# A change to a kernel

A Trainium2 kernel in raw Bass. Each change is traced through the code before it is run; then its result is given, and at the end why.

## The inputs

From the reference program:

~~~python
kernel_name = 'mk_adaln_attn_ffn_d2_seqx_r4_74af43'
~~~

The reference program's inputs, by name, type and shape:

~~~text
x: float32 [4, 512, 512]
fside_BxSxS_0: float32 [4, 512, 512]
cond_512: float32 [4, 128]
L0_cond_w: float32 [512]
L0_cond_u: float32 [512]
L0_attn_in_proj_w: float32 [2320, 512]
L0_attn_conv_w: float32 [1280, 4]
L0_attn_conv_b: float32 [1280]
L0_attn_dt_bias: float32 [16]
L0_attn_A_log: float32 [16]
L0_attn_D_skip: float32 [16]
L0_attn_norm_w: float32 [1024]
L0_attn_out_proj_w: float32 [512, 1024]
L0_cond2_w: float32 [512]
L0_cond2_u: float32 [512]
L0_ffn_gate_w: float32 [8, 512]
L0_ffn_gate_b: float32 [8]
L0_ffn_w1: float32 [8, 1024, 512]
L0_ffn_b1: float32 [8, 1024]
L0_ffn_w2: float32 [8, 512, 512]
L0_ffn_b2: float32 [8, 512]
L1_cond_w: float32 [512]
L1_cond_u: float32 [512]
L1_attn_w_q: float32 [512, 2048]
L1_attn_w_kv: float32 [512, 1024]
L1_attn_w_dense: float32 [2048, 512]
L1_cond2_w: float32 [512]
L1_cond2_u: float32 [512]
L1_ffn_gate_w: float32 [1408, 512]
L1_ffn_up_w: float32 [1408, 512]
L1_ffn_down_w: float32 [512, 1408]
L1_ffn_gate_s: float32 [1408]
L1_ffn_up_s: float32 [1408]
L1_ffn_down_s: float32 [512]
~~~

## The kernel

This version passes the check below. Parts that the changes do not touch are left out, as marked.

~~~python
from contextlib import ExitStack
import numpy as np
import concourse.bass as bass
from concourse import mybir
F32, F32R, BF16, I32 = mybir.dt.float32, mybir.dt.float32r, mybir.dt.bfloat16, mybir.dt.int32
ALU, ACT, AX = mybir.AluOpType, mybir.ActivationFunctionType, mybir.AxisListType
P = 128
BATCH, T, C = 4, 512, 512
KC = C // P
TB = T // P
N_GATES = 4
TILES = BATCH * KC
EXP30 = float(np.exp(np.float32(30.0)))
HEADS_M, HD, D_IN = 16, 64, 1024
# ... lines 15 to 23 left out
TOKENS = BATCH * T
NT = TOKENS // P
NBLK = (2 * TOKENS + E * (P - 1)) // P
# ... lines 27 to 52 left out
G_MAMBA = 4
G_MOE = 1 + G_MAMBA * BATCH
# ... lines 55 to 63 left out
def network(nc, xT, fT, condT, cols_d, rows_d, w_in_d, w_out_d, moe_d, gw_d, bias_d, rc_d, att_d, ffn_d, outT):
    g_dram = nc.dram_tensor("gates", (N_GATES * TILES, P, T), F32, kind="Internal").ap()
    u_dram = nc.dram_tensor("u_tok", (TOKENS, C), F32, kind="Internal").ap()
    y_dram = nc.dram_tensor("y_slot", (NBLK * P, C), F32, kind="Internal").ap()
# ... lines 68 to 70 left out
    with ctx:
        def sem(name):
            return ctx.enter_context(nc.semaphore(name))
        def sb(name, shape, dt=F32, stack=ctx):
            return stack.enter_context(nc.sbuf_tensor(name, shape, dt))
        XT = sb("XT", [P, KC, BATCH * T])
# ... lines 77 to 91 left out
        pos_i = sb("pos_i", [P, 2, NT], I32)
        we = sb("we", [P, 2, NT])
# ... lines 94 to 97 left out
        bank = [ctx.enter_context(nc.psum_tensor(f"bank{i}", [P, 512], F32)) for i in range(8)]
# ... lines 99 to 106 left out
        g_v = sb("g_v", [P, 4, T], F32, gs_)
        g_eu = sb("g_eu", [P, 2, T], F32, gs_)
        g_s = sb("g_s", [P, 2, 2, T], F32, gs_)
        with ExitStack() as s:
            w_out = sb("w_out", [P, XC, C], F32, s)
            um = sb("um", [P, KC, T], F32, s)
            xa = sb("xa", [P, XC, T], F32, s)
            xdt = sb("xdt", [P, TB, D_IN], F32, s)
# ... lines 115 to 133 left out
            eps_c = sb("eps_c", [P, 1], F32, s)
        acc = [lm[:, 0, 0, :], lm[:, 0, 1, :]]
        tz = lm[:, 1, :, :]
# ... lines 137 to 143 stand in the diff
            ug = sb("ug", [P, 3, C], F32, s)
            bu_hi = sb("bu_hi", [P, KC, P], F32R, s)
            bu_lo = sb("bu_lo", [P, KC, P], F32R, s)
            m_t = sb("m_t", [P, I_MOE], F32, s)
            m_y = sb("m_y", [P, I_MOE], F32, s)
            by_hi = sb("by_hi", [P, KC, P], F32R, s)
            by_lo = sb("by_lo", [P, KC, P], F32R, s)
            m_o = sb("m_o", [P, 2, C], F32, s)
            bias_u = sb("bias_u", [P, 3, 2 * I_MOE], F32, s)
            idx = sb("idx", [P, NBLK], I32, s)
            idx_now = sb("idx_now", [P, 3], I32, s)
            tab = sb("tab", [P, 4, NBLK + 1], I32, s)
        bias_dn = g_v[:, 0:2, :]
        with ExitStack() as s:
            sb("pad_m", [P, 3, MOE_W], F32, s)
            uf1 = sb("uf1", [P, BATCH, KC, T], F32, s)
            rc = sb("rc", [P, N_RC], F32, s)
            e_hi = sb("e_hi", [P, 2, NBLK + 1], F32, s)
            lg, ex, gt, eq, pre, wx, sel1, sel2, posm, incl, excl, rtmp = (sb(f"rt{i}", [P, NT, E], F32, s) for i in range(12))
            mx8 = sb("mx8", [P, NT, 8], F32, s)
            r4 = sb("r4", [P, 2, NT], F32, s)
            nb = sb("nb", [P, 3, E], F32, s)
            posf = sb("posf", [P, 3, 2, NT], F32, s)
# ... lines 167 to 169 left out
            with ExitStack() as s2:
                ut = sb("ut", [P, 4, C], F32, s2)
            with ExitStack() as s2:
                oh_r = sb("oh_r", [P, 2 * NT, P], BF16, s2)
                oh_j = sb("oh_j", [P, 2 * NT, NBLK], F32, s2)
                oh_v = sb("oh_v", [P, 2 * NT, 2, NBLK], BF16, s2)
        gs_.close()
        with ExitStack() as s:
# ... lines 178 to 189 left out
            with ExitStack() as s2:
                aw_hi = sb("aw_hi", [P, ATT_W], F32R, s2)
                aw_lo = sb("aw_lo", [P, ATT_W], F32R, s2)
                with ExitStack() as s3:
                    og = sb("og", [P, TB, 2, C], F32, s3)
# ... lines 195 to 215 left out
        loaded, x_loaded, w_loaded = sem("loaded"), sem("x_loaded"), sem("w_loaded")
# ... lines 217 to 219 left out
        g_out = [sem(f"g_out{i}") for i in range(3)]
# ... lines 221 to 223 left out
        g_fetched = [sem(f"g_fetched{b}") for b in range(BATCH)]
# ... lines 225 to 236 left out
        out_done, x_added = sem("out_done"), sem("x_added")
        last_tanh, last_u, ut_T = sem("last_tanh"), sem("last_u"), sem("ut_T")
        ut_copied = [sem(f"ut_copied{i}") for i in range(2)]
        ut_stored = [sem(f"ut_stored{i}") for i in range(4)]
# ... lines 241 to 270 left out
        FIRST, FIRST_DMA = 1, 16
# ... lines 272 to 275 left out
        SB = (R0, R1), PJ, (YD, YO)
        BC = SM, EB
        UT, LGP, SPARE = bank[4:7], bank[7], bank[0]
# ... lines 279 to 284 stand in the diff
        PR_AT = [0, 128, 384, 768]
        def tok(b):
            return bass.ds(b * T, T)
# ... lines 288 to 291 left out
        def keep_busy(n, into=SPARE):
            mm = None
            for _ in range(n):
                mm = nc.tensor.matmul(into[:].rearrange("p (a l) -> p a l", a=TB), ident_b[:],
     causal_b[:].unsqueeze(1).to_broadcast([P, TB, P]), start=True, stop=True)
            return mm
# ... lines 298 to 318 left out
        def finish(sp, s, count, per):
            n = 0
            for b in range(BATCH):
                sp.wait_ge(s, count - per * (BATCH - 1 - b))
                sp.dma_start(o_view[:, :, b * T:(b + 1) * T], XT[:, :, b * T:(b + 1) * T]).then_inc(stored, 16)
                n += 16
            sp.wait_ge(stored, n)
        def g_values(s):
            return (g_v[:, 0:2, :], g_v[:, 2:4, :], g_v[:, 2:4, :], a_v[:])[s]
        def g_uses(k, s):
            return k // 2 if s < LATE else k - G_MOE
        def g_load(eng, k, s):
            eng.wait_ge(g_out[min(s, LATE)], g_uses(k, s) * 16 + FIRST_DMA)
            src = fT[bass.ds((k * 2 + G_VEC) % TILES, 2)].rearrange("o p t -> p o t")
            eng.dma_start(g_values(s), src).then_inc(g_in[min(s, LATE)], 16)
        def g_store(eng, k, s):
            eng.wait_ge(g_pool, k * P_PAIR + P_PAIR)
            dst = g_dram[bass.ds(k * 2 + G_VEC, 2)].rearrange("o p t -> p o t")
            eng.dma_start(dst, g_values(s)).then_inc(g_out[min(s, LATE)], 16)
# ... lines 338 to 388 left out
        def gate_inverse(eng, k, s, half=None):
            r = g_tile(s, 1)[2]
            eng.wait_ge(g_pool, k * P_PAIR + P_DENS)
            if half is None:
# ... lines 393 to 396 left out
        def gate_products(eng, k, s, t):
            v, e, ek, eu = g_tile(s, t)
            mult = nc.gpsimd.tensor_tensor
            eng.wait_ge(g_clamped, k * 4 + (2 * t + 2))
            mult(e, ek, v, ALU.mult)
            eng.drain()
            mult(v, eu, v, ALU.mult).then_inc(g_pool, 1)
        def gate_add(eng, k, s, t):
            v, e, ek, eu = g_tile(s, t)
            eng.wait_ge(g_vec, k * V_PAIR + V_SUMS[t])
            nc.gpsimd.tensor_tensor(eu, eu, ek, ALU.add).then_inc(g_pool, 1)
            nc.gpsimd.tensor_tensor(v, v, e, ALU.add).then_inc(g_pool, 1)
        def gate_den_product(eng, k, s):
            (_, d0, _, _), (_, d1, r, _) = g_tile(s, 0), g_tile(s, 1)
            eng.drain()
            eng.wait_ge(g_vec, k * V_PAIR + V_DENS[1])
            nc.gpsimd.tensor_tensor(r, d0, d1, ALU.mult).then_inc(g_pool, 1)
        def gate_result(eng, k, s):
            (v0, d0, _, _), (v1, d1, r, _) = g_tile(s, 0), g_tile(s, 1)
            mult = nc.gpsimd.tensor_tensor
            eng.wait_ge(g_vec, k * V_PAIR + V_PAIR)
            mult(d1, r, d1, ALU.mult)
            mult(d0, r, d0, ALU.mult)
            eng.drain()
# ... lines 421 to 437 stand in the diff
            return trip + G_MOE, LATE
        def pre_values(i):
            return (xdt, state)[i][:, 0, :].rearrange("p (t n) -> p t n", t=2)
        def pre_tile(i, t):
            sums = (xdt, state)[i][:, 1:3, :]
            eu = xdt[:, 3, t * T:(t + 1) * T] if i == 0 else sq[:, t, :]
# ... lines 444 to 446 left out
        def _(sp):
            for counted in (*g_out, gm_fetched):
                sp.sem_inc(counted, FIRST_DMA)
            sp.dma_start(cols[:], cols_d).then_inc(loaded, 16)
            sp.dma_start(condT_s[:], condT).then_inc(loaded, 16)
            sp.dma_start(rows[:], rows_d).then_inc(loaded, 16)
            for i in range(2):
                sp.dma_start(pre_values(i), fT[2 * i:2 * i + 2].rearrange("o p t -> p o t")).then_inc(pre_in, 16)
            sp.dma_start(gw[:], gw_d).then_inc(loaded, 16)
            for k in range(2):
                g_load(sp, k, k)
            for b in range(BATCH):
                sp.dma_start(XT[:, :, b * T:(b + 1) * T], x_view[:, :, b * T:(b + 1) * T]).then_inc(x_loaded, 16)
            def gates(b, last):
                for r in range(G_MAMBA):
                    k, s = mamba_pair(b, r)
                    g_store(sp, k - 1, 1 - s)
                    if last and r == G_MAMBA - 1:
                        sp.wait_ge(g_out[1], FIRST_DMA + 16 * (G_MOE // 2))
                        g_load(sp, G_MOE, LATE)
# ... lines 467 to 469 left out
                if not last:
                    fetch_gate(0, b + 1, um[:], gm_fetched)
                else:
                    for nxt in range(BATCH):
                        fetch_gate(1, nxt, uf1[:, nxt], g_fetched[nxt])
                    g_store(sp, G_MOE - 1, 0)
            def fetch_gate(layer, b, dst, fetched):
                first = TILES * layer + b * KC
                pairs = (first + KC - G_VEC) // 2
                if layer < 2:
                    counts = [pairs // 2, pairs // 2]
                else:
                    counts = [min((pairs + 1) // 2, (G_MOE + 1) // 2), min(pairs // 2, G_MOE // 2), max(pairs - G_MOE, 0)]
                for stored_, n in zip(g_out, counts):
                    sp.wait_ge(stored_, FIRST_DMA + 16 * n)
# ... lines 485 to 489 left out
            sp.wait_ge(x_added, KC * BATCH)
            sp.dma_start(rc[:], rc_d).then_inc(loaded, 16)
# ... lines 492 to 495 left out
            def dn_bias(e):
                if e:
                    sp.wait_ge(dn_bias_in, 16 * e)
                sp.dma_start(bias_dn[:, e % 2, :], bias_d[e][:, 2 * I_MOE:]).then_inc(dn_bias_in, 16)
            def stage(e):
                for p in range(M_PIECES):
# ... lines 502 to 504 left out
                    if p == 0:
                        up_bias(e)
                        if e > 1:
# ... lines 508 to 514 stand in the diff
            for e in range(1, E):
                stage(e)
            sp.wait_ge(w_split, M_PIECES * (E - 1) + 1)
            dn_bias(E - 1)
            sp.wait_ge(dn_done, FIRST + NBLK)
            for i in range(2):
                sp.wait_ge(y_stored[i], FIRST_DMA + 16 * ((NBLK + 1 - i) // 2))
            def att_load(g, part):
# ... lines 523 to 526 left out
            fetch_gate(2, 0, u_g[:, :, 0:T], g_fetched[0])
            g_store(sp, G_ATT - 1, LATE)
# ... lines 529 to 531 left out
            for b in range(1, BATCH):
                fetch_gate(2, b, u_g[:, :, b * T:(b + 1) * T], g_fetched[b])
# ... lines 534 to 540 left out
            def ffn_stage(s, before, par):
                if before is not None:
# ... lines 543 to 545 left out
            for b in range(BATCH):
# ... lines 547 to 549 left out
                fetch_gate(3, b, u_g[:, :, b * T:(b + 1) * T], g_fetched[b])
                if b == BATCH - 2:
                    sp.wait_ge(g_out[LATE], FIRST_DMA + 16 * (N_PAIRS - G_MOE))
# ... lines 553 to 559 left out
        def _(pool):
# ... lines 561 to 580 left out
            def pair_gate(k, s):
                for t in range(2):
                    gate_products(pool, k, s, t)
                for t in range(2):
                    gate_add(pool, k, s, t)
                gate_den_product(pool, k, s)
                gate_result(pool, k, s)
# ... lines 588 to 609 left out
            combine(um[:, 0, :], v0, d1, ALU.mult).then_inc(pre_pool, 1)
            combine(um[:, 1, :], v1, d0, ALU.mult).then_inc(pre_pool, 1)
            pre_add(1, 1)
# ... lines 613 to 619 stand in the diff
                    pool.wait_ge(tu_done, j - 2)
                nc.gpsimd.tensor_copy(idx_now[:, q:q + 1], idx[:, bass.ds(j, 1)])
                pool.drain()
                nc.gpsimd.indirect_dma_start(ug[:, q, :], None, u_dram, bass.IndirectOffsetOnAxis(
                    ap=idx_now[:, q:q + 1], axis=0)).then_inc(gathered[q], 16)
            pool.wait_ge(route_vec, IDX_READY)
            for i in range(4):
# ... lines 627 to 632 stand in the diff
                    gather(trip * MOE_BLOCKS + (3 + i), i % 3)
                ahead(0)
                ahead(1)
                gate_products(pool, k, s, 0)
                gate_products(pool, k, s, 1)
                ahead(2)
                gate_add(pool, k, s, 0)
                ahead(3)
                gate_add(pool, k, s, 1)
                gate_den_product(pool, k, s)
                ahead(4)
                gate_result(pool, k, s)
# ... lines 645 to 652 left out
            def first_outputs():
                pool.wait_ge(dn_done, FIRST + NBLK)
                for i in range(2):
                    pool.wait_ge(y_stored[i], FIRST_DMA + 16 * ((NBLK + 1 - i) // 2))
                for a in range(TB):
                    gather_out(a)
            tail = moe_pair(NBLK // MOE_BLOCKS)
            gate_products(pool, *tail, 0)
            gate_products(pool, *tail, 1)
            gate_add(pool, *tail, 0)
            gate_add(pool, *tail, 1)
            gate_den_product(pool, *tail)
            first_outputs()
            gate_result(pool, *tail)
            for a in range(TB, NT):
                gather_out(a)
            pool.wait_ge(cb_T, NT)
            with pool.Fori(0, GROUPS - 1) as u:
                k = u * 2 + G_ATT
                gate_products(pool, k, ATT, 0)
                att_lo(pool, nc.gpsimd, u + 2, 0)
                gate_products(pool, k, ATT, 1)
                gate_add(pool, k, ATT, 0)
                att_lo(pool, nc.gpsimd, u + 2, 2)
                gate_add(pool, k, ATT, 1)
                gate_den_product(pool, k, ATT)
                gate_result(pool, k, ATT)
                att_lo(pool, nc.gpsimd, u + 2, 1)
                pair_gate(k + 1, ATT)
        @block.scalar
        def _(act):
            for counted in (*y_stored,):
                act.sem_inc(counted, FIRST_DMA)
# ... lines 686 to 688 left out
            act.wait_ge(loaded, 64)
            A(dec0[:], cols[:, COLS["w"]:COLS["w"] + 16], ACT.Exp).then_inc(setup_act, 1)
            act.wait_ge(setup_act, 1)
            A(dec0[:], dec0[:], ACT.Exp, scale=-1.0).then_inc(setup_act, 1)
            A(a_neg[:], rows[:, HEADS_M:2 * HEADS_M], ACT.Exp).then_inc(setup_act, 1)
            act.wait_ge(route_mm, COND_DONE)
            A(tf[:], bank[0][:, 0:BATCH], ACT.Tanh, scale=0.5).then_inc(setup_act, 1)
            def gate(pair, t):
                gate_exps(act, *pair, t)
# ... lines 698 to 709 left out
            def tanh_x(k, b, dst, reused):
                if reused is not None:
                    act.wait_ge(u_ready, FIRST + reused)
                A(dst, XT[:, :, tok(b)], ACT.Tanh, scale=0.5).then_inc(x_tanh, 1)
            act.wait_ge(pre_in, 48)
            for j in range(XC):
                A(w_out[:, j, :], w_out[:, j, :], ACT.Copy, scale=col("norm_w", j)).then_inc(setup_act, 1)
            for j in range(XC):
                A(d_diag[:, j, :], ident[:], ACT.Copy, scale=col("d_skip", j)).then_inc(setup_act, 1)
            act.wait_ge(x_loaded, 16 * BATCH)
            tanh_x(0, 0, txm, None)
            with act.Fori(0, BATCH) as b:
                act.wait_ge(dt_proj, b + 1)
                A(dtT, EB[0:HEADS_M, :], ACT.Copy).then_inc(dt_copied, 1)
                gate(mamba_pair(b, 0), 0)
                act.wait_ge(dt_abs, b + 1)
                A(d_e[:], d_a[:], ACT.Exp, scale=-1.0).then_inc(dt_exp, 1)
                gate(mamba_pair(b, 0), 1)
                def first_tap(q, ch):
# ... lines 729 to 731 left out
                    A(acc[q % 2], PJ[q % 2][:], ACT.Identity, bias=col("conv_b", ch),
                      scale=col("conv_w", 4 * ch + 3)).then_inc(tap0, 1)
# ... lines 734 to 740 left out
                for q, ch in enumerate(CONV_ORDER):
                    first_tap(q, ch)
                    if q == 1:
# ... lines 744 to 746 left out
                        A(csT[0:HEADS_M, :], EB[0:HEADS_M, :], ACT.Copy).then_inc(ct_hi, 1)
                    if q == 6:
                        gate(mamba_pair(b, 1), 0)
                        gate(mamba_pair(b, 1), 1)
# ... lines 751 to 757 left out
                    if 4 <= q < 4 + TB:
                        tb = q - 4
                        act.wait_ge(bc_done, TB * b + tb + 1)
                        A(b_tok[:, tb, :], BC[tb % 2][:, 192:320], ACT.Copy).then_inc(bc_copied, 1)
                        A(cb[:, tb, :], BC[tb % 2][:, 320:448], ACT.Copy).then_inc(bc_copied, 1)
                z_silu(PAIRS - 1)
                conv_silu(N_CONV - 1, CONV_ORDER[-1])
                gate(mamba_pair(b, 2), 0)
# ... lines 766 to 770 left out
                for j in range(PAIRS):
# ... lines 772 to 780 left out
                    if j == 1:
                        gate(mamba_pair(b, 2), 1)
                    if j == PAIRS - 1:
                        gate(mamba_pair(b, 3), 0)
                    if j >= 2:
                        square(j - 2)
# ... lines 787 to 813 stand in the diff
                act.wait_ge(g_done, j + 1)
                if not (isinstance(j, int) and j == 0):
                    act.wait_ge(y_ready, j)
                A(m_t[:], UG[q][:], ACT.Tanh, scale=0.851).then_inc(m_tanh, 1)
            def u_hi_copy(j):
                act.wait_ge(tu_done, j + 1)
                A(bu_hi[:].rearrange("p k t -> p (k t)"), TP[:], ACT.Copy).then_inc(bu_hi_ready, 1)
            def fill_up(packed, q):
                act.wait_ge(up_bias_in, packed % 8 * 16 + 16)
                for t, half in ((UG, 0), (UL, 1)):
# ... lines 824 to 828 left out
                    A(t[q][:], src, ACT.Copy).then_inc(filled, 1)
            def fill_dn(j, packed):
                act.wait_ge(dn_bias_in, packed % 8 * 16 + 16)
                act.wait_ge(out_copied, FIRST + j)
                src = bias_dn[:, bass.ds(packed % 2, 1), :].rearrange("p o w -> p (o w)")
                A(DN[:], src, ACT.Copy, scale=2.0).then_inc(filled, 1)
# ... lines 835 to 837 left out
            def split_hi(e, slot, pieces=range(M_PIECES)):
                for p in pieces:
# ... lines 840 to 843 left out
                    A(dst, m_stage[:, o], ACT.Copy).then_inc(mw_hi_ready, 1)
# ... lines 845 to 849 left out
            def block_act(pair, h, q, nxt, packed, last):
                it = pair * 2 + h
                j = it * 3 + q
                k, s = moe_pair(pair)
                def inner_hi():
                    act.wait_ge(ty_done, j + 1)
                    A(by_hi[:].rearrange("p k t -> p (k t)"), TP[:], ACT.Copy).then_inc(by_hi_ready, 1)
# ... lines 857 to 859 left out
                else:
                    flag, e = nxt
                    with act.If(flag != 0):
# ... lines 863 to 880 left out
                if (h, q) == (1, 2):
                    gate((k + 1, s), 0)
                    gate((k + 1, s), 1)
                o = (3 * h + q) % 2
                more = (q < 1) if last else (h, q) != (1, 2)
                nxt = next_expert(j + 1, last) if more else None
                ahead = [packed_of(j + 3, last)] if (q < 0 if last else (h, q) != (1, 2)) else []
                act.wait_ge(dn_done, FIRST + j + 1)
                act.wait_ge(y_stored[o], pair * 48 + (FIRST_DMA + 16 * ((3 * h + q) // 2)))
                A(m_o[:, o, :], DN[:], ACT.Copy, scale=0.5).then_inc(out_copied, 1)
                if (h, q) == (1, 0):
                    g_store(act, k, s)
# ... lines 893 to 897 left out
                return nxt, packed[1:] + ahead
            act.wait_ge(route_mm, BITS_SET)
            fill_up(0, 0)
# ... lines 901 to 912 stand in the diff
                for h in range(2):
                    for q in range(3):
                        nxt, packed = block_act(pair, h, q, nxt, packed, False)
            nxt = next_expert(NBLK - 3, True)
            packed = [packed_of(NBLK - 3 + i, True) for i in range(3)]
            for q in range(3):
                nxt, packed = block_act(NBLK // 6, 0, q, nxt, packed, True)
            def gated_input(b, ffn=False):
# ... lines 921 to 924 left out
                A(u_in[:, :, tok(b % BATCH)], XT[:, :, tok(b % BATCH)], ACT.Tanh, scale=0.5).then_inc(x_tanh, 1)
                if ffn:
                    input_hi(b, ffn)
            def input_hi(b, ffn=False):
# ... lines 929 to 931 left out
                A(u_hi[:, :, tok(b % BATCH)], u_in[:, :, tok(b % BATCH)], ACT.Copy).then_inc(u_hi_ready, 1)
            def first_input():
                def tanh_part(c):
                    A(u_in[:, c, tok(0)], XT[:, c, tok(0)], ACT.Tanh, scale=0.5).then_inc(x_tanh, 1)
                def hi_part(c):
                    act.wait_ge(u_ready, FIRST + 2 * BATCH + c)
                    A(u_hi[:, c, tok(0)], u_in[:, c, tok(0)], ACT.Copy).then_inc(u_hi_ready, 1)
# ... lines 939 to 945 left out
            def spread_weights(b):
                if b:
                    act.wait_ge(cb_T, TB * b)
                for a in range(b * TB, (b + 1) * TB):
                    for k in range(2):
                        A(w_diag[:, a % TB, k, :], ident[:], ACT.Copy, scale=we[:, k, a:a + 1]).then_inc(w_spread, 1)
            def att_hi(n, part):
                act.wait_ge(a_staged[part], 16 * n)
                o = slice(*PART[part])
                A(aw_hi[:, o], aw_in[:, o], ACT.Copy).then_inc(aw_hi_ready[part], 1)
            def k_hi_copy(i):
# ... lines 957 to 959 left out
                A(k_hi[:], PP[KV_BANK][:], ACT.Copy).then_inc(k_hi_ready, 1)
            def vt_copy(i):
                act.wait_ge(v_done, i + 1)
                A(vT[:], PP[KV_BANK][:], ACT.Copy).then_inc(vt_copied, 1)
            def v_hi_copy(i):
                act.wait_ge(vt_done, i + 1)
                A(v_hi[:], TT_[0][:].rearrange("p (a d) -> p a d", a=TB), ACT.Copy).then_inc(v_hi_ready, 1)
            def q_hi_copy(i, h):
                act.wait_ge(q_done, HPG * i + h + 1)
                A(q_hi[:, h % 2, :], PP[Q_BANK[h]][:], ACT.Copy).then_inc(q_hi_ready, 1)
            def probs_exp(i, h):
# ... lines 971 to 973 left out
                for qb in range(TB):
                    bk, c0, _ = S_AT[qb]
                    w = (qb + 1) * P
                    A(probs[:, h % 2, PR_AT[qb]:PR_AT[qb] + w], S_[bk][:, c0:c0 + w], ACT.Exp,
                      bias=nmx[:, h % 2, qb:qb + 1], scale=SCALE,
                      accum_out=rsum[:, h % 2, qb:qb + 1]).then_inc(exp_done, 1)
            def pt_hi_copy(i, h):
                for r, (bk, w, c0) in enumerate(T_GROUP):
                    act.wait_ge(t_done, 3 * (HPG * i + h) + r + 1)
                    A(pt_hi[:, c0:c0 + w], TT_[bk][:, 0:w], ACT.Copy).then_inc(pt_hi_ready, 1)
            def ctx_hi(i, h):
                act.wait_ge(c_done, FIRST + HPG * i + h + 1)
                A(cx_hi[:, h, :], PP[C_BANK[h]][:], ACT.Copy).then_inc(c_hi_ready, 1)
# ... lines 987 to 990 left out
            act.wait_ge(g_out[LATE], FIRST_DMA + 16 * (G_ATT - G_MOE))
# ... lines 992 to 1062 left out
            def ffn_hi(s, par, uses, free):
# ... lines 1064 to 1066 left out
                A(fw_hi[:, par, :], f_stage[:, par, :], ACT.Copy).then_inc(fw_hi_ready, 1)
            def ffn_y(s, b):
# ... lines 1069 to 1073 left out
                A(f_t[:], FG[b % 2][:], ACT.Tanh, scale=f_sc[:, 0:1]).then_inc(f_tanh, 1)
                A(f_u[:], FU[b % 2][:], ACT.Copy, scale=f_sc[:, 1:2]).then_inc(f_lin, 1)
                act.wait_ge(f_yready, FIRST + k + 1)
                A(f_hi[:, b % 2, :], f_y[:], ACT.Copy).then_inc(f_hi_ready, 1)
# ... lines 1078 to 1094 left out
        def _(dve):
# ... lines 1096 to 1100 left out
            dve.wait_ge(loaded, 64)
# ... lines 1102 to 1134 left out
            def scans(pair, t):
                gate_scans(dve, *pair, t)
# ... lines 1137 to 1143 left out
            def dens(pair):
                gate_dens(dve, *pair)
            def inverse(pair):
                gate_inverse(dve, *pair)
# ... lines 1148 to 1253 left out
            setup.inc(V.tensor_tensor(um[:, 2, :], v0, d1, ALU.mult))
            setup.inc(V.tensor_tensor(um[:, 3, :], v1, d0, ALU.mult))
            setup.wait()
            dve.wait_ge(masks_ready, N_MASKS)
            def gated(k, u, tx, fetched, n):
                dve.wait_ge(x_tanh, k + 1)
                dve.wait_ge(fetched, 16 * n)
                V.scalar_tensor_tensor(u, tx, 1.0, u, ALU.add, ALU.mult).then_inc(u_ready, 1)
            step = Steps(dve, dve_step)
# ... lines 1263 to 1269 stand in the diff
            dens((0, 0))
            inverse((0, 0))
            with dve.Fori(0, BATCH) as b:
# ... lines 1273 to 1318 left out
                def weighted(ch):
                    dve.wait_ge(x_transposed, XC * b + ch + 1)
                    for dst, n, factor in ((state, TB - 1, dts), (xdt, TB, dt_t)):
                        out = dst[:, :, ch * P:(ch + 1) * P].rearrange("p a (h d) -> p a h d", h=2)
                        ins = V.tensor_tensor(out, by_token(XB[ch % 2][:], n, ch), of_heads(factor, n, ch), ALU.mult)
                        if factor is dt_t:
# ... lines 1325 to 1328 left out
                for q, ch in enumerate(CONV_ORDER):
# ... lines 1330 to 1335 left out
                    elif q < 3:
                        scans(first, q - 1)
# ... lines 1338 to 1345 left out
                    elif q == 4:
                        inverse(first)
# ... lines 1348 to 1350 left out
                    elif q > 6:
                        if q < 9:
                            scans(second, q - 7)
# ... lines 1354 to 1357 left out
                dens(second)
# ... lines 1359 to 1385 left out
                inverse(second)
                third, fourth = mamba_pair(b, 2), mamba_pair(b, 3)
                for j in range(PAIRS):
# ... lines 1389 to 1411 left out
                    elif j == 5:
                        dens(third)
                    elif j == 6:
                        inverse(third)
# ... lines 1416 to 1434 stand in the diff
                    dve.wait_ge(out_done, KC * b + m + 1)
                    V.tensor_tensor(tz[:, m % 2, :], OB[m][:], rms_inv, ALU.mult).then_inc(ob_read, 1)
                    dve.wait_ge(ob_read, KC * b + (KC + m + 1))
                    V.tensor_tensor(XT[:, m, tok(b)], XT[:, m, tok(b)], tz[:, m % 2, :], ALU.add).then_inc(x_added, 1)
# ... lines 1439 to 1443 left out
            def rconst(name, n, at=0):
                return rc[:, RC[name] + at:RC[name] + at + n]
# ... lines 1446 to 1461 stand in the diff
            each(V.tensor_tensor(lg[:], LGP[:, 0:NT * E].rearrange("p (a e) -> p a e", a=NT), gb, ALU.add))
            for a in range(NT):
# ... lines 1464 to 1469 left out
            rst = rconst("rst", NT * E)
# ... lines 1471 to 1480 left out
            dve.wait_ge(last_tanh, KC + 1)
# ... lines 1482 to 1487 left out
            each(V.tensor_copy(excl[:].rearrange("p a e -> p (a e)").rearrange("p (e a) -> p e a", e=E),
                               LGP[:, 256:384].rearrange("p (a e) -> p e a", a=NT)))
            each(V.tensor_tensor_scan(incl[:].rearrange("p a e -> p (a e)"), rconst("rst2", NT * E),
# ... lines 1491 to 1495 left out
            each(V.tensor_tensor(cmp_, by_e[:, :, NT - 1:NT].to_broadcast([P, E, NT]),
                                 rconst("full", NT).unsqueeze(1).to_broadcast([P, E, NT]), ALU.is_gt))
# ... lines 1498 to 1501 left out
            route.inc(V.tensor_tensor(posm[:], LGP[:, 128:256].rearrange("p (a e) -> p a e", a=NT),
# ... lines 1503 to 1512 left out
            def choices(i, n):
                return posf[:, i].rearrange("p k a -> p (k a)").unsqueeze(2).to_broadcast([P, 2 * NT, n])
            dve.wait_ge(route_mm, U_DONE)
            for i in range(4):
                dve.wait_ge(ut_stored[i], 16 * (NT // 4))
            route.inc(V.tensor_tensor(oh_r[:], choices(2, P), rconst("iota", P).unsqueeze(1).to_broadcast([P, 2 * NT, P]),
                                      ALU.is_equal))
            assert route.n == AT_ROWS, route.n
            each(V.tensor_tensor(oh_j[:], choices(1, NBLK), rconst("iota", NBLK).unsqueeze(1).to_broadcast([P, 2 * NT, NBLK]),
                                 ALU.is_equal))
            route.inc(V.tensor_tensor(oh_v[:, :, 0, :], oh_j[:], rconst("blk", 2 * NT).unsqueeze(2).to_broadcast([P, 2 * NT, NBLK]),
# ... lines 1524 to 1543 left out
            route.inc(V.tensor_copy(pos_i[:], posf[:, 0]))
            each(V.tensor_tensor(wx[:], wx[:], r4[:, 1, :].unsqueeze(2).to_broadcast(wide), ALU.mult))
            for k, sel in enumerate((sel1, sel2)):
# ... lines 1547 to 1552 stand in the diff
                    o = slice(p * M_PIECE, (p + 1) * M_PIECE)
                    hi, lo = ((mw[:, slot, i, o] if isinstance(slot, int) else mw[:, bass.ds(slot, 1), i, o].rearrange("p o w -> p (o w)"))
                              for i in range(2))
# ... lines 1556 to 1575 left out
            def block_dve(pair, h, q, nxt, last):
                j = pair * 6 + (3 * h + q)
                k, s = moe_pair(pair)
# ... lines 1579 to 1587 left out
                else:
                    flag, e = nxt
                    with dve.If(flag != 0):
# ... lines 1591 to 1604 left out
                elif (h, q) == (0, 2):
                    dens((k, s))
                    inverse((k, s))
# ... lines 1608 to 1619 left out
            clamp(moe_pair(0), 0)
            clamp(moe_pair(0), 1)
            with dve.Fori(0, NBLK // 6) as pair:
                nxt = next_expert(pair * 6, False)
                for h in range(2):
                    for q in range(3):
                        nxt = block_dve(pair, h, q, nxt, False)
            nxt = next_expert(NBLK - 3, True)
            for q in range(3):
                nxt = block_dve(NBLK // 6, 0, q, nxt, True)
# ... lines 1630 to 1634 left out
            def gated_input(b, ffn=False):
# ... lines 1636 to 1639 left out
                dve.wait_ge(g_fetched[b], 16 * layer)
                V.scalar_tensor_tensor(u, u, 1.0, u_g[:, :, tok(b % BATCH)], ALU.add, ALU.mult).then_inc(u_ready, 1)
                if ffn:
                    input_lo(b, ffn)
            def input_lo(b, ffn=False):
# ... lines 1645 to 1647 left out
                V.tensor_tensor(u_lo[:, :, tok(b % BATCH)], u, u_hi[:, :, tok(b % BATCH)].bitcast(F32), ALU.subtract).then_inc(u_split, 1)
# ... lines 1649 to 1689 left out
            def first_input():
                def gate_part(c):
                    u = u_in[:, c, tok(0)]
                    dve.wait_ge(x_tanh, 2 * BATCH + c)
                    V.scalar_tensor_tensor(u, u, 1.0, u_g[:, c, tok(0)], ALU.add, ALU.mult).then_inc(u_ready, 1)
# ... lines 1695 to 1698 left out
                dve.wait_ge(g_fetched[0], 32)
# ... lines 1700 to 1859 left out
        def _(pe):
# ... lines 1861 to 1864 left out
            pe.wait_ge(loaded, 64)
# ... lines 1866 to 1868 left out
            with pe.Fori(0, BATCH) as b:
# ... lines 1870 to 1957 left out
                for j in range(PAIRS):
# ... lines 1959 to 1962 left out
                    for tb in range(TB):
                        for hh in range(2):
                            M(YD[hh * HD:(hh + 1) * HD, tb * P:(tb + 1) * P], xdt[:, tb, (2 * j + hh) * HD:(2 * j + hh + 1) * HD],
# ... lines 1966 to 1991 left out
            for b in range(BATCH):
                if b < BATCH - 1:
                    pe.wait_ge(u_ready, FIRST + BATCH + b + 1)
                else:
                    pe.wait_ge(last_u, KC)
# ... lines 1997 to 2009 stand in the diff
            pe.wait_ge(x_added, KC * BATCH)
            pe.wait_ge(loaded, 64 + 16)
            keep_busy(10)
            pe.wait_ge(route_vec, MASK_READY)
# ... lines 2014 to 2021 stand in the diff
            mm.then_inc(route_mm, 1)
            for at in (AT_POSITION, AT_ROWS):
                pe.wait_ge(dve_step, DVE_MAMBA * BATCH + at)
                keep_busy(8, UL[2])
            pe.wait_ge(route_vec, ONEHOT_READY)
            for c in range(2 * NT):
                mm = M(LGP[:, 0:2 * NBLK], oh_r[:, c, :], oh_v[:, c].rearrange("p v j -> p (v j)"), start=(c == 0), stop=(c == 2 * NT - 1))
            mm.then_inc(route_mm, 1)
            keep_busy(8, UL[2])
            def product(out, x_hi, x_lo, slot, c0):
                for kc in range(KC):
                    o = slice(c0 + kc * C, c0 + (kc + 1) * C)
# ... lines 2034 to 2071 left out
            keep_busy(12, UL[2])
# ... lines 2073 to 2106 left out
            def query(i, h):
                if h == 3:
                    pe.wait_ge(aw_split[2], i // BATCH + 1)
                project(PP[Q_BANK[h]], A_Q + h * C, i % BATCH).then_inc(q_done, 1)
# ... lines 2111 to 2330 left out
~~~

## The check

Each version is built for the chip and then run in the instruction-level simulator with its race detector on. The run must end, and the outputs must be finite and agree with the reference within bounds. A version can fail by a data race, a semaphore race, a deadlock, NaN or inf, wrong values, a read of memory that it has not written, or a refusal by the build. The simulator fills memory that was never written with NaN and refuses most reads of bytes that still belong to an earlier tile.

## Change 1, to the kernel above

~~~diff
--- before.py
+++ after.py
@@ -137,7 +137,7 @@
         rms_inv = e2[:, 0, :]
         dtT = e2[0:HEADS_M, 1, :]
         txm = lm[:, :, :, :].rearrange("p a h t -> p (a h) t")
-        tx_moe = xdt[:, 0:2, :].rearrange("p a (h t) -> p (a h) t", h=2)
+        tx_moe = [um[:], *(xdt[:, i:i + 2, :].rearrange("p a (h t) -> p (a h) t", h=2) for i in (0, 2))]
         with ExitStack() as s:
             m_stage = sb("m_stage", [P, MOE_W], F32, s)
             mw = sb("mw", [P, 2, 2, MOE_W], F32R, s)
@@ -279,6 +279,8 @@
         AT_PREFIX, AT_POSITION, AT_ROWS = 35, 44, 48
         UG, UL, DN, TP = bank[0:3], bank[3:6], bank[6], bank[7]
         IN_PARTS = 3
+        ACT_TILES = 3 * TB
+        LAST_PAIR = G_MOE - 1, (G_MOE - 1) % 2
         S_, TT_, PP = bank[0:3], bank[3:5], bank[5:8]
         FG, FU, FD = bank[0:2], bank[2:4], bank[4:8]
         S_AT = [(2, 256, 256), (2, 0, 256), (1, 0, 384), (0, 0, 512)]
@@ -421,17 +423,17 @@
             mult(v0, v0, d1, ALU.mult).then_inc(g_pool, 1)
             mult(v1, v1, d0, ALU.mult).then_inc(g_pool, 1)
             eng.drain()
-        def token_copies(eng, b):
-            odd = eng is nc.vector
-            for tb in range(1 if odd else 0, TB, 2):
-                a = b * TB + tb
-                eng.wait_ge(ut_T, a + 1)
-                if b:
-                    eng.wait_ge(ut_stored[tb], 16 * b)
-                if odd:
-                    nc.vector.tensor_copy(ut[:, tb, :], UT[a % 3][:]).then_inc(ut_copied[1], 1)
-                else:
-                    nc.scalar.activation(ut[:, tb, :], UT[a % 3][:], ACT.Copy).then_inc(ut_copied[0], 1)
+        def token_copy(eng, a):
+            tb = a % TB
+            eng.wait_ge(ut_T, a + 1)
+            if a >= TB:
+                eng.wait_ge(ut_stored[tb], 16 * (a // TB))
+            if eng is nc.vector:
+                nc.vector.tensor_copy(ut[:, tb, :], UT[a % 3][:]).then_inc(ut_copied[1], 1)
+            else:
+                nc.scalar.activation(ut[:, tb, :], UT[a % 3][:], ACT.Copy).then_inc(ut_copied[0], 1)
+        def copies(a):
+            return (ut_copied[0], a + 1) if a < ACT_TILES else (ut_copied[1], a + 1 - ACT_TILES)
         def mamba_pair(b, r):
             return b * G_MAMBA + (1 + r), (1 + r) % 2
         def moe_pair(trip):
@@ -508,7 +510,7 @@
                             dn_bias(e - 1)
             up_bias(0)
             for a in range(NT):
-                sp.wait_ge(ut_copied[a % 2], a // 2 + 1)
+                sp.wait_ge(*copies(a))
                 sp.dma_start(u_dram[a * P:(a + 1) * P, :], ut[:, a % 4, :]).then_inc(ut_stored[a % 4], 16)
             sp.wait_ge(g_out[0], FIRST_DMA + 16 * ((G_MOE + 1) // 2))
             dn_bias(0)
@@ -613,7 +615,11 @@
             with pool.Fori(0, G_MOE // 2) as two:
                 for s in range(2):
                     pair_gate(two * 2 + s, s)
-            pair_gate(G_MOE - 1, (G_MOE - 1) % 2)
+            for t in range(2):
+                gate_products(pool, *LAST_PAIR, t)
+            for t in range(2):
+                gate_add(pool, *LAST_PAIR, t)
+            gate_den_product(pool, *LAST_PAIR)
             pool.wait_ge(x_added, KC * BATCH)
             def gather(j, q):
                 if not (isinstance(j, int) and j < 3):
@@ -627,6 +633,7 @@
                 pool.wait_ge(ut_stored[i], 16 * (NT // 4))
             for j in range(3):
                 gather(j, j)
+            gate_result(pool, *LAST_PAIR)
             with pool.Fori(0, NBLK // MOE_BLOCKS) as trip:
                 k, s = moe_pair(trip)
                 def ahead(i):
@@ -787,27 +794,25 @@
                 square(PAIRS - 2)
                 gate(mamba_pair(b, 3), 1)
                 square(PAIRS - 1)
+                with act.If(b == BATCH - 1):
+                    act.wait_ge(x_added, KC * (BATCH - 1))
+                    for nxt in range(BATCH - 1):
+                        tanh_x(BATCH + nxt, nxt, tx_moe[nxt], None)
                 act.wait_ge(ssq_done, PAIRS * (b + 1))
                 A(rms_inv, SM[:], ACT.Sqrt, scale=1.0 / D_IN, bias=eps_c[:]).then_inc(rms_done, 1)
                 with act.If(b < BATCH - 1):
                     tanh_x(b + 1, (b + 1) % BATCH, txm, b + 1)
-                with act.If(b == BATCH - 1):
-                    act.wait_ge(x_added, KC * (BATCH - 1))
-                    for nxt in range(BATCH - 1):
-                        tanh_x(BATCH + nxt, nxt, tx_moe, BATCH + nxt)
             def last_sequence(m):
                 act.wait_ge(x_added, KC * (BATCH - 1) + m + 1)
-                A(tx_moe[:, m, :], XT[:, m, tok(BATCH - 1)], ACT.Tanh, scale=0.5).then_inc(last_tanh, 1)
+                A(tx_moe[1][:, m, :], XT[:, m, tok(BATCH - 1)], ACT.Tanh, scale=0.5).then_inc(last_tanh, 1)
             act.wait_ge(u_ready, FIRST + 2 * BATCH - 1)
-            for m in range(KC - 1):
+            for m in range(KC):
                 last_sequence(m)
-            token_copies(act, 0)
-            last_sequence(KC - 1)
             for p in range(M_PIECES):
                 o = slice(p * M_PIECE, (p + 1) * M_PIECE)
                 act.dma_start(m_stage[:, o], moe_d[0][:, o]).then_inc(m_staged[p], 16)
-            for b in range(1, BATCH):
-                token_copies(act, b)
+            for a in range(ACT_TILES):
+                token_copy(act, a)
             act.wait_ge(route_vec, LG_SUB)
             A(ex[:], lg[:], ACT.Exp).then_inc(last_tanh, 1)
             def up_tanh(j, q):
@@ -901,12 +906,12 @@
             split_hi(0, 0)
             act.wait_ge(route_vec, IDX_READY)
             act.wait_ge(route_vec, TAB_READY)
-            gate(moe_pair(0), 0)
-            gate(moe_pair(0), 1)
             u_hi_copy(0)
             up_tanh(0, 0)
             fill_up(packed_of(1, True), 1)
             u_hi_copy(1)
+            gate(moe_pair(0), 0)
+            gate(moe_pair(0), 1)
             with act.Fori(0, NBLK // 6) as pair:
                 nxt = next_expert(pair * 6, False)
                 packed = [packed_of(pair * 6 + i, False) for i in range(3)]
@@ -1263,7 +1268,7 @@
             def mamba_input(b):
                 gated(b, um[:].rearrange("p k t -> p (k t)"), txm.rearrange("p k t -> p (k t)"), gm_fetched, b + 1)
             def moe_input(b):
-                gated(BATCH + b, uf1[:, b].rearrange("p k t -> p (k t)"), tx_moe.rearrange("p k t -> p (k t)"), g_fetched[b], 1)
+                gated(BATCH + b, uf1[:, b].rearrange("p k t -> p (k t)"), tx_moe[b].rearrange("p k t -> p (k t)"), g_fetched[b], 1)
             mamba_input(0)
             scans((0, 0), 0)
             scans((0, 0), 1)
@@ -1416,19 +1421,21 @@
                     elif j == 7:
                         clamp(fourth, 0)
                         clamp(fourth, 1)
-                scans(fourth, 0)
-                scans(fourth, 1)
+                with dve.If(b < BATCH - 1):
+                    scans(fourth, 0)
+                    scans(fourth, 1)
+                with dve.If(b == BATCH - 1):
+                    for m in range(BATCH - 1):
+                        moe_input(m)
                 dve.wait_ge(rms_done, b + 1)
                 step.inc(V.reciprocal(rms_inv, rms_inv))
                 with dve.If(b < BATCH - 1):
                     mamba_input(b + 1)
-                dens(fourth)
+                    dens(fourth)
                 for m in range(KC):
-                    if m < BATCH - 1:
-                        with dve.If(b == BATCH - 1):
-                            moe_input(m)
-                    else:
-                        inverse(fourth)
+                    if m == KC - 1:
+                        with dve.If(b < BATCH - 1):
+                            inverse(fourth)
                     if m == 0:
                         step.wait()
                         dve.wait_ge(u_ready, FIRST + b + 2)
@@ -1446,16 +1453,18 @@
             def each(ins):
                 route.inc(ins)
                 route.wait()
-            token_copies(dve, 0)
             dve.wait_ge(g_fetched[BATCH - 1], 16)
             for m in range(KC):
                 dve.wait_ge(last_tanh, m + 1)
                 u = uf1[:, BATCH - 1, m, :]
-                V.scalar_tensor_tensor(u, tx_moe[:, m, :], 1.0, u, ALU.add, ALU.mult).then_inc(last_u, 1)
-            for b in range(1, BATCH):
-                token_copies(dve, b)
-                if b == 2:
-                    dve.wait_ge(loaded, 64 + 16)
+                V.scalar_tensor_tensor(u, tx_moe[1][:, m, :], 1.0, u, ALU.add, ALU.mult).then_inc(last_u, 1)
+            scans(LAST_PAIR, 0)
+            scans(LAST_PAIR, 1)
+            for a in range(ACT_TILES, NT):
+                if a == NT - 1:
+                    dens(LAST_PAIR)
+                token_copy(dve, a)
+            dve.wait_ge(loaded, 64 + 16)
             wide = [P, NT, E]
             dve.wait_ge(route_mm, LGP_DONE)
             gb = rows[:, 2 * HEADS_M:2 * HEADS_M + E].unsqueeze(1).to_broadcast(wide)
@@ -1547,6 +1556,7 @@
                 each(V.tensor_tensor(rtmp[:], sel[:], wx[:], ALU.mult))
                 each(V.tensor_reduce(we[:, k, :], rtmp[:], AX.X, ALU.add))
             dve.wait_ge(route_vec, TAB_READY)
+            inverse(LAST_PAIR)
             def split_lo(e, slot, pieces=range(M_PIECES)):
                 for p in pieces:
                     dve.wait_ge(mw_hi_ready, M_PIECES * e + p + 1)
@@ -1997,13 +2007,11 @@
                 for tb in range(TB):
                     a, o = b * TB + tb, slice(tb * P, (tb + 1) * P)
                     if a >= 3:
-                        keep_busy({3: 12, 7: 16}.get(a, 0))
-                        pe.wait_ge(ut_copied[(a - 3) % 2], (a - 3) // 2 + 1)
+                        keep_busy({3: 6}.get(a, 0))
+                        pe.wait_ge(*copies(a - 3))
                     for kc in range(KC):
                         mm = transposed(UT[a % 3][:, kc * P:(kc + 1) * P], uf1[:, b, kc, o])
                     mm.then_inc(ut_T, 1)
-                    if a >= 3:
-                        keep_busy(2)
                     for kc in range(KC):
                         mm = M(LGP[:, a * E:(a + 1) * E], uf1[:, b, kc, o], gw[:, kc, :], start=(kc == 0), stop=(kc == KC - 1))
             mm.then_inc(route_mm, 1)
@@ -2014,8 +2022,8 @@
             gt2 = gt[:].rearrange("p a e -> p (a e)")
             M(LGP[:, 128:256], rc[:, RC["before"]:RC["before"] + P], gt2, start=True, stop=True).then_inc(route_mm, 1)
             M(LGP[:, 256:384], ones[:], gt2, start=True, stop=True).then_inc(route_mm, 1)
-            for i in range(2):
-                pe.wait_ge(ut_copied[i], NT // 2)
+            pe.wait_ge(ut_copied[0], ACT_TILES)
+            pe.wait_ge(ut_copied[1], NT - ACT_TILES)
             pe.wait_ge(dve_step, DVE_MAMBA * BATCH + AT_PREFIX)
             for into in (*UG, *UL, DN):
                 mm = keep_busy(1, into)
~~~

### Trace

1. The diff, in order.
- `tx_moe` becomes three buffers: `um`, `xdt[:, 0:2]`, `xdt[:, 2:4]`.
- New constants `ACT_TILES = 12` and `LAST_PAIR = (16, 0)`.
- `token_copies` becomes `token_copy`/`copies`: tiles 0 to 11 on ScalarE (`ut_copied[0]`), 12 to 15 on VectorE (`ut_copied[1]`).
- SP: waits `copies(a)` before storing `u_dram`.
- Pool: the last pair keeps products, adds and den product; `gate_result` moves behind the three gathers.
- ScalarE: three MoE tanhs move ahead of `rms_inv` without `u_ready` waits; last-sequence tanh goes to `tx_moe[1]`; copies follow; `gate(moe_pair(0))` moves later.
- VectorE: `moe_input` moves ahead of `rms_done`; for b = 3 the scans, dens and inverse of `fourth` leave the loop. Scans and dens run around the token copies, `inverse(LAST_PAIR)` after `TAB_READY`.
- PE: fewer `keep_busy` calls, waits on `copies(a - 3)`, final waits 12 and 4.

2. Token tiles. For a = 0, `copies` gives (`ut_copied[0]`, 1); for a = 11, (`ut_copied[0]`, 12); for a = 12, (`ut_copied[1]`, 1); for a = 15, (`ut_copied[1]`, 4). Each semaphore has one producing engine, in tile order. PE at a = 3 waits for copy 0 before refilling `UT[0]`; at a = 15, for copy 12. A copy of a = 12 waits `ut_stored[0] >= 48`, that is the stores of tiles 0, 4 and 8. Slots and counts agree; PE's final waits of 12 and 4 total 16 tiles.

3. Is `um` free when the early tanh writes it at b = 3? That tanh comes after `square(PAIRS - 1)` on ScalarE, whose queue has by then consumed the dt, conv and z projections of that sequence, and these are the printed results made from `um`. SP refetches `um` only under `if not last`. For `xdt`, the printed reader is the `YD` matmul of each j; the last square consumes the y of the last pair. The wait lines inside `square` are left out. Nothing printed shows a late reader.

4. Are the moved `moe_input` calls satisfiable? VectorE needs `x_tanh >= 5, 6, 7` and `g_fetched[0..2] >= 16`. The tanhs need `x_added >= 12`, reached at the end of b = 2. `g_fetched` comes from `fetch_gate(1, nxt, ...)` inside SP's `gates(b, last)`, after `g_store(sp, k - 1, 1 - s)` for k = 13 to 16, that is pairs 12 to 15. Pair 15 is `third` of b = 3; `inverse(third)` stays at j == 6, ahead of `moe_input`. So these fetches can be issued, and the calls close.

5. Where does pair 16 complete now? `mamba_pair(3, 3)` = (3·4 + 4, 0) = (16, 0), which is `LAST_PAIR`. Its two final `g_pool` increments are the products in `gate_result`, after `eng.wait_ge(g_vec, k * V_PAIR + V_PAIR)`. VectorE reaches that count only with `inverse(LAST_PAIR)`, now behind `dve.wait_ge(route_vec, TAB_READY)`. Pool reaches `gate_result` only after `pool.wait_ge(route_vec, IDX_READY)` and the loop ending in `pool.wait_ge(ut_stored[i], 16 * (NT // 4))`, a wait for all four stores per slot.

6. Who waits for pair 16 early? In SP's `gates`, the `last` branch ends with `g_store(sp, G_MOE - 1, 0)`, unchanged. That call begins `eng.wait_ge(g_pool, k * P_PAIR + P_PAIR)` with k = 16, that is 17·P_PAIR, the pair's complete count. Since Pool issues pair 16 in order and increments the last two only in `gate_result`, no earlier increment can meet it.

7. What does SP still owe after that store? In the printed order come `sp.wait_ge(x_added, KC * BATCH)`, `sp.dma_start(rc[:], rc_d).then_inc(loaded, 16)`, and later the loop of `u_dram` stores with `.then_inc(ut_stored[a % 4], 16)`. Until pair 16 completes, SP issues none of them.

The call of `gates` itself is in left-out lines; can it stand after those instructions? The printed dependencies decide this. `moe_input(0)` at b = 3 needs `g_fetched[0]`, signalled only by the fetches in this same `last` branch or by later layers. VectorE adds to `x_added` for b = 3 only after `moe_input`. If `gates(last)` stood after SP's wait for 16 on `x_added`, those two would block each other. So it stands before that wait, and its trailing `g_store` does too.

8. Closing the circle with numbers.
- SP stands at `g_pool >= 17·P_PAIR`.
- Pool, in order, stands before `gate_result(LAST_PAIR)` at `route_vec >= IDX_READY`, and past that at `ut_stored[i] >= 64`.
- `ut_stored` is raised only by SP's `u_dram` stores, behind the blocked `g_store`.
- VectorE copies tile 12 only after `ut_stored[0] >= 48`; with no store, it stands there. ScalarE already stands at a = 4, which needs `ut_stored[0] >= 16`.
- Even past these, VectorE's `loaded >= 80` needs the `rc` load: `cols`, `condT`, `rows` and `gw` supply 64.

Could another queue perform these stores? ScalarE's printed DMAs there load `moe_d[0]` and do not touch `ut_stored`. No printed line breaks the ring.

9. Does the earlier code avoid the ring? There VectorE ran `scans`, `dens` and `inverse` of `fourth` inside b = 3, and Pool's whole `pair_gate(16)` preceded its `x_added` wait. Thus SP's store of pair 16 needed nothing that SP itself had yet to issue. The change moves the producer behind SP's later work and leaves the consumer where it was.

10. Remaining places. Products of pair 16 on Pool need the clamps, still at j == 7; the adds need the scans, now issued right after the `last_u` loop, before the blocked copy. `gate(moe_pair(0))` moving behind `u_hi_copy(1)` concerns slot `LATE` and is never reached. PE stalls on `copies` of tile 4 when a = 7 is reached.

11. Weighing. The possible concern over reuse of `um` and `xdt` did not yield a conflict. The wait cycle SP → Pool → SP, with ScalarE and VectorE hung on the same missing `ut_stored`, holds on every schedule, because each link is program order plus a sole producer. The forecast is that the run stops in the routing prologue, with ScalarE at tile 4 and SP at the store of pair 16.

Verdict before the run: it deadlocks (chance of passing: 3 in 100).

### Result

The version deadlocked.

~~~text
DeadlockException: Deadlock detected!
simulate(): machine quiescent with 31 timeline(s) still parked — deadlock:
  core 0 I-1554: parked on SemWait { wait: SyncWait { sync_type: semaphore, id: 168, ant_name: Some("ut_stored0"), wait_mode: sem_ge_imm, wait_value: Some(16), wait_reg: None }, receive_overhead_ns: 8 }
  core 0 I-264: parked on SemWait { wait: SyncWait { sync_type: semaphore, id: 117, ant_name: Some("g_pool"), wait_mode: sem_ge_imm, wait_value: Some(153), wait_reg: None }, receive_overhead_ns: 0 }
  core 0 I-5489: parked on SemWait { wait: SyncWait { sync_type: semaphore, id: 165, ant_name: Some("ut_T"), wait_mode: sem_ge_imm, wait_value: Some(13), wait_reg: None }, receive_overhead_ns: 11 }
  core 0 I-663: parked on SemWait { wait: SyncWait { sync_type: semaphore, id: 116, ant_name: Some("g_vec"), wait_mode: sem_ge_imm, wait_value: Some(236), wait_reg: None }, receive_overhead_ns: 35 }
  core 0 I-9009: parked on SemWait { wait: SyncWait { sync_type: semaphore, id: 166, ant_name: Some("ut_copied0"), wait_mode: sem_ge_imm, wait_value: Some(5), wait_reg: None }, receive_overhead_ns: 29 }
[cut]
~~~

## Trying a fix

Steps 5 to 8 found it. `g_pool` >= 153 is SP's early `g_store` of pair 16; `ut_stored0` >= 16 is ScalarE at tile 4; `ut_copied0` >= 5 is PE at tile 7. Only that store must move behind the `u_dram` stores, before the `g_out[0]` wait that counts it.

~~~diff
--- before.py
+++ after.py
@@ -475,5 +475,4 @@
                     for nxt in range(BATCH):
                         fetch_gate(1, nxt, uf1[:, nxt], g_fetched[nxt])
-                    g_store(sp, G_MOE - 1, 0)
             def fetch_gate(layer, b, dst, fetched):
                 first = TILES * layer + b * KC
@@ -513,4 +512,5 @@
                 sp.wait_ge(*copies(a))
                 sp.dma_start(u_dram[a * P:(a + 1) * P, :], ut[:, a % 4, :]).then_inc(ut_stored[a % 4], 16)
+            g_store(sp, G_MOE - 1, 0)
             sp.wait_ge(g_out[0], FIRST_DMA + 16 * ((G_MOE + 1) // 2))
             dn_bias(0)
~~~

SP now issues the `rc` load and all sixteen token stores before it waits for pair 16, so routing can reach `TAB_READY`, `inverse(LAST_PAIR)` and `gate_result`. The store still precedes `dn_bias(0)`, which overwrites the same `g_v` slot, and the count of `g_out[0]` is unchanged. The remaining risk is a fault the deadlock hid: reuse of `um`, or left-out waits around pair 17. Chance of passing: 83 in 100.

The patched version passed the check.

The run confirms that the deadlock is gone and that no second fault shows in the simulator; the patched version was not run on a chip. The patch cures the fault. SP's `dn_bias(0)` and `stage(1)` wait for `inverse(LAST_PAIR)` and `gate_result`, but the patch did not add that dependence: the unchanged `g_out[0]` wait counts the store of pair 16, and change 1 moved the completion of that pair. "Only that store must move" is too strong: completing pair 16 before the `x_added` wait, as earlier, would also open the ring.

## Why change 1 failed

A queue issues in order, so a wait must not need anything which that same queue issues later. The rule comes from the code and the message. Before the change `dens(fourth)` and `inverse(fourth)` ran inside the loop and Pool's whole `pair_gate(16)` preceded its `x_added` wait, so pair 16 needed nothing SP still owed.

A chip would hang too (not run): the Trainium skill's page on debugging hangs names unsatisfiable semaphore waits as a cause.

The trace in hindsight. The forecast was right. Steps 6 and 7 decided it: SP's unchanged store of pair 16 precedes the `u_dram` stores.

Step 8 is false on two stops. "stands before `gate_result(LAST_PAIR)` at `route_vec >= IDX_READY`": Pool meets `gate_den_product` first, which needs `dens`, and that is not yet issued; likely the `g_vec` 236 wait. "VectorE copies tile 12 only after `ut_stored[0] >= 48`; with no store, it stands there": it stands one wait earlier, at `ut_T >= 13`. Step 11 carries both errors on: the ring that stopped is not SP → Pool → SP alone but runs from Pool through VectorE, PE and ScalarE back to SP, and VectorE is a link in it, waiting for PE rather than on `ut_stored` itself.

The ScalarE stop at tile 4 and the PE stop at a = 7 are confirmed. Step 7 placed the left-out call of `gates` by inference; the parked `g_pool` 153 bears it out. Step 3 leaned on left-out lines; the patched version keeps that buffer reuse and shows no fault in the simulator.

To carry over. When a producer's work is moved later on some engines, find each unmoved wait that counts the moved work, and check what that waiting queue must still issue before the moved work can be done. If the wait moves too, check the buffer it protected, here `bias_dn` over `g_v`.
